# A change to a kernel

A Trainium2 kernel in raw Bass. Each change is traced through the code before it is run; then its result is given, and at the end why.

## The inputs

From the reference program:

~~~python
kernel_name = 'mk_macaron_d1_jaxref_r8_72c62c'
~~~

The reference program's inputs, by name, type and shape:

~~~text
L0_attn_x: float32 [4, 512, 256]
L0_attn_wq_codes: float32 [256, 2048]
L0_attn_wq_scales: float32 [8, 2048]
L0_attn_bq: float32 [2048]
L0_attn_wk_codes: float32 [256, 2048]
L0_attn_wk_scales: float32 [8, 2048]
L0_attn_bk: float32 [2048]
L0_attn_wv_codes: float32 [256, 2048]
L0_attn_wv_scales: float32 [8, 2048]
L0_attn_bv: float32 [2048]
L0_attn_wo_codes: float32 [2048, 256]
L0_attn_wo_scales: float32 [64, 256]
L0_attn_bo: float32 [256]
L0_ffn_router_w: float32 [16, 256]
L0_ffn_gate_w: float32 [16, 256, 128]
L0_ffn_up_w: float32 [16, 256, 128]
L0_ffn_down_w: float32 [16, 128, 256]
L0_ffn_shared_gate_w: float32 [256, 256]
L0_ffn_shared_up_w: float32 [256, 256]
L0_ffn_shared_down_w: float32 [256, 256]
~~~

## The kernel

This version passes the check below. Parts that the changes do not touch are left out, as marked.

~~~python
from contextlib import ExitStack
import concourse.bass as bass
from concourse import mybir
P = 128
F32 = mybir.dt.float32
F32R = mybir.dt.float32r
BF16 = mybir.dt.bfloat16
F16 = mybir.dt.float16
I32 = mybir.dt.int32
U32 = mybir.dt.uint32
ALU = mybir.AluOpType
ACT = mybir.ActivationFunctionType
# ... lines 13 to 16 left out
B, S, D = 4, 512, 256
NTOK = B * S
NT = NTOK // P
KT = D // P
H, HD = 16, 128
QB = S // P
NE, TOPK, FE, FS = 16, 2, 128, 256
HG = 4
NG = H // HG
UNITS = B * H
# ... lines 27 to 32 left out
REGION = NTOK + P
# ... lines 34 to 38 left out
W_SH = KT * 2 * FS + (FS // P) * D
W_EX = KT * 2 * FE + D
# ... lines 41 to 49 left out
PARTS_G = 4 * HG
# ... lines 51 to 66 left out
O_SH = O_XT + 2 * KT * NTOK
# ... lines 68 to 80 left out
        self.t, self.at = tensor, start
# ... lines 82 to 85 left out
class Steps:
    def __init__(self, eng, sem):
        self.eng, self.sem, self.n = eng, sem, 0
    def did(self, ins):
        ins.then_inc(self.sem, 1)
        self.n += 1
    def settle(self):
        self.eng.wait_ge(self.sem, self.n)
    def link(self, ins):
        self.did(ins)
        self.settle()
class Views:
    pass
SEMAPHORES = (
    "cst_in rw_in rw tri b_in bo_in bo bias w_hi w_lo e_in dv av pool_steps "
    "pre_in pre_mul pre_out "
    "rstd0 rstda rstd1 ve0 vea ve1 lnact xn_act0 xn_acta xn_act1 xn_dve0 xn_dvea xn_dve1 xn_pool1 "
    "xt0 xta xt1 xt_hi0 xt_hia xt_hi1 xt_lo0 xt_loa xt_lo1 "
    "lg0 lg1 lg_sb rk_sb l_read0 l_read1 hot0 hot1 e2 rank0 rank1 cnt pos0 pos1 posp "
# ... lines 105 to 108 left out
    "wprep q k v s o y q_hi q_lo k_hi k_lo v_hi v_lo max exp sums rsum p_a p_b cast_pool o_hi o_lo y_add sh_out sh_in"
).split()
def build(nc, t):
    with ExitStack() as ctx:
# ... lines 113 to 121 left out
        R = sb("R", [P, R_WORDS], F32R)
# ... lines 123 to 130 left out
        m.mv = sb("mv", [P, NT, 2])
        m.ln = sb("ln", [P, 2, 4, QB])
        m.rstd = sb("rstd", [P, 2, NT])
        m.rw = sb("rw", [P, KT, 2, NE], F32R)
# ... lines 135 to 153 left out
        m.bank = [ctx.enter_context(nc.psum_tensor(f"bank{i}", [P, 512], F32)) for i in range(8)]
# ... lines 155 to 159 left out
        m.xT = R[:, O_XT:O_SH].rearrange("p (l k n) -> p l k n", l=2, k=KT)
# ... lines 161 to 167 left out
        m.xsT = c.cut(2 * 2 * 2 * KT * P).rearrange("p (b l j n) -> p b l j n", b=2, l=2, j=2)
        m.hrT = c.cut(2 * 2 * 2 * P).rearrange("p (b l n) -> p b l n", b=2, l=2)
        c = Carver(R, O_Z)
        m.Wv = c.cut(2 * 2 * KT * HG * HD).rearrange("p (g l k n) -> p g l k n", g=2, l=2, k=KT)
        m.V = c.cut(2 * 2 * QB * HG * HD).rearrange("p (i l b n) -> p i l b n", i=2, l=2, b=QB)
        m.Wh = c.cut(HG * 3 * 2 * PART).rearrange("p (h a l n) -> p h a l n", h=HG, a=3, l=2)
# ... lines 174 to 183 left out
        m.xna = Yw[:, TOPK * QB * D:2 * TOPK * QB * D].rearrange("p (b t d) -> p b t d", b=2, t=QB)
# ... lines 185 to 190 left out
        m.rwT = Pw[:, 2 * P:2 * P + KT * NE].rearrange("p (k e) -> p k e", k=KT)
# ... lines 192 to 205 left out
        m.lg_sb = c.cut(2 * QB * NE)
        m.rk_sb = c.cut(QB * NE)
# ... lines 208 to 248 left out
def shared_banks(f, step):
    return (6, 0) if f == 0 and step < EARLY[0] else (0, 6)
def shared_place(m, f, k):
    if k < 2 * EARLY[f]:
        return m.sg_first[:, k % 2].rearrange("p (i d) -> p i d", i=2)
    return m.sg_later[:, k % 2]
LANDING = {(0, 0): 0, (0, 2): 2, (0, 3): 3, (1, 0): 0, (1, 1): 1}
def landing(m, f, b, k, i):
    if (f, b) in LANDING:
        q, half = LANDING[f, b], i % 2
        at = q * S + half * D
        return m.xT[:, k, i // 2, at:at + D].bitcast(F32)
    if (f, b) == (1, B - 1):
        return m.yx[:, k, i, :]
    return m.yb[:, 0, k, i, :]
def s_bank(m, qb):
    return m.bank[2 + qb]
def halves(a):
    return a.rearrange("p (i d) -> p i d", i=2)
def batch_of(u):
# ... lines 269 to 275 stand in the diff
END = {2: ("Ta", 1, 1), 3: ("V", 5), 4: ("V", 7), 6: ("Ta", 2, 1), 7: ("V", 9), 8: ("V", 11),
       10: ("Ta", 3, 1), 11: ("V", 13), 12: ("V", 15)}
END.update({t: ("V", t + 3) for t in range(13, 53)})
# ... lines 279 to 285 stand in the diff
CHOSEN = {59: 0, 62: 1}
RSTD = {u + 1: x for u, x in list(STATS.items()) + list(STATS_END.items())}
def weight_work():
    work = {1: [("o", 0, 0)], 2: [("o", 0, 1)], 3: [("o", 0, 2)], 4: [("o", 0, 3)]}
    for g in range(1, NG):
        first = 16 * g
        for hh in range(HG):
            at = 4 + hh // 2 if g == 1 else first - 8 + hh // 2
            work.setdefault(at, []).append(("v", g, hh))
        for hh in range(HG):
            work.setdefault(first - HG + hh, []).extend([("q", g, hh), ("k", g, hh)])
        for hh in range(HG):
            work.setdefault(first + max(0, hh - 1), []).append(("o", g, hh))
    return work
WEIGHTS_AT = weight_work()
FETCH_LAST = {1: (0, 1, 2), 2: (3, 4, 5), 3: (6, 7)}
BIAS_O = {18: (0,), 19: (1, 2), 20: (3,)}
# ... lines 303 to 306 left out
PIECES = 4
def part_of(kind, g, hh):
    return g * PARTS_G + {"v": hh, "q": HG + 2 * hh, "k": HG + 2 * hh + 1, "o": 3 * HG + hh}[kind]
# ... lines 310 to 313 left out
def sync_program(nc, sp, t, m, s):
# ... lines 315 to 323 left out
    sp.dma_start(m.rwT[:], t["router"].rearrange("p (k e) -> p k e", k=KT)).then_inc(s["rw_in"], 16)
# ... lines 325 to 332 left out
    def empty_piece(i):
        e, n = i // PIECES, P // PIECES
        r0, rows = e * REGION + i % PIECES * (REGION // PIECES), REGION // PIECES
        sp.dma_start(m.xs_dram[1][r0:r0 + rows, :].rearrange("(p a) d -> p (a d)", p=n),
# ... lines 337 to 339 left out
    def flip(u, half):
        sp.wait_ge(s["p_a"], QB * u + 2 * half + 2)
        sp.wait_ge(s["p_b"], QB * u + 2 * half + 2)
# ... lines 343 to 397 left out
    for n in range(4, 3 * HG):
# ... lines 399 to 404 left out
    for u in range(UNITS):
# ... lines 406 to 409 left out
        for kind, g, hh in WEIGHTS_AT.get(u + 1, ()):
            part(part_of(kind, g, hh))
        if u == 11:
            sp.wait_ge(s["comb0"], B)
            sp.wait_ge(s["xta"], KT * B)
# ... lines 415 to 429 left out
        if u == 61:
            sp.wait_ge(s["o"], UNITS - 4)
# ... lines 432 to 435 left out
    sp.wait_ge(s["cast_pool"], 8 * (UNITS - 1))
    sp.dma_start(m.sh_words, m.sh_dram).then_inc(s["sh_in"], 16)
    sp.wait_ge(s["k"], UNITS)
    sp.wait_ge(s["q"], UNITS)
    sp.wait_ge(s["y"], UNITS - 3)
    expert(8)
    sp.wait_ge(s["s"], 4 * UNITS)
    expert(12)
    sp.wait_ge(s["y"], UNITS - 2)
    expert(9)
    sp.wait_ge(s["o"], UNITS)
    for e in (13, 14, 15, 5, 6, 7):
        expert(e)
    sp.wait_ge(s["y"], UNITS - 1)
    expert(10)
    sp.wait_ge(s["y"], UNITS)
# ... lines 452 to 462 left out
def pool_program(nc, pool, m, s):
    rows_of = lambda q: m.rows[:, QB * q:QB * q + QB, :]
    def to_experts(f, q, k):
        for i in range(QB):
            n = QB * q + i
            nc.gpsimd.indirect_dma_start(
                out=m.xs_dram[f], out_offset=bass.IndirectOffsetOnAxis(ap=m.pos[:, k, n:n + 1], axis=0),
                in_=rows_of(q)[:, i, :], in_offset=None).then_inc(s["scat0" if q < QB - 1 else "scat_3"], 16)
# ... lines 471 to 487 left out
    for q in range(QB):
# ... lines 489 to 492 left out
        if q == QB - 1:
            pool.wait_ge(s["behind"], 1)
            pool.wait_ge(s["xt_hi0"], KT * QB)
# ... lines 496 to 499 left out
    st = Steps(pool, s["pool_steps"])
    pool.wait_ge(s["b_in"], 16)
    nc.gpsimd.tensor_scalar(m.bias[:, 0, :], m.bias[:, 0, :], SM_SCALE, None, ALU.mult).then_inc(s["bias"], 1)
    nc.gpsimd.tensor_scalar(m.bias[:, 2, :], m.bias[:, 2, :], P_SCALE, None, ALU.mult).then_inc(s["bias"], 1)
    values = [("v", 0, i) for i in range(HG)]
    others = [(a, 0, i) for i in range(HG) for a in "qk"]
    def scaled(kind, g, hh):
# ... lines 507 to 509 left out
        if kind == "q":
            st.link(nc.gpsimd.tensor_scalar(scales, scales, SM_SCALE, None, ALU.mult))
        st.link(nc.gpsimd.tensor_tensor(codes, codes, scales, ALU.mult))
    def halved(kind, g, hh):
        codes = m.raw[:, 0, part_of(kind, g, hh) % 4, :]
        if kind == "v":
            wait(pool, s["v"], 16 * g - 16)
            hi, lo = (m.Wv[:, g % 2, l, :, hh * HD:(hh + 1) * HD] for l in range(2))
            src = codes.rearrange("p (k n) -> p k n", k=KT)
# ... lines 519 to 556 left out
    for j in range(TOPK * QB):
        fetch(0, 1, j)
        if j < HG - 1:
            halved(*values[j + 1])
        else:
            weights(*others[j - HG + 1])
    stored(0, 2)
    pool.wait_ge(s["gu"], 6)
    for j in range(TOPK * QB):
        fetch(0, 2, j)
        if j < HG - 1:
            weights(*others[HG + 1 + j])
    def normalize(q):
        pool.wait_ge(s["rstd1"], q + 1)
        for i in range(QB * q, QB * q + QB):
            nc.gpsimd.tensor_scalar(m.rows[:, i, :], m.X[:, i, :], m.mv[:, i, 0:1], m.rstd[:, 0, i:i + 1],
                                    ALU.subtract, ALU.mult).then_inc(s["xn_pool1"], 1)
        pool.wait_ge(s["xn_pool1"], QB * (q + 1))
    rank = m.rk_sb.rearrange("p (t e) -> p t e", e=NE).unsqueeze(1).broadcast_to([P, TOPK, QB, NE])
    def positions(q):
        g, hot = nc.gpsimd, m.hot[:, q % 2]
        pool.wait_ge(s["rk_sb"], q + 1)
        st.link(g.tensor_tensor(hot, hot, rank, ALU.mult))
        for n in (8, 4, 2, 1):
            st.link(g.tensor_tensor(hot[:, :, :, 0:n], hot[:, :, :, 0:n], hot[:, :, :, n:2 * n], ALU.add))
        g.tensor_copy(m.pos[:, :, QB * q:QB * q + QB], hot[:, :, :, 0]).then_inc(s["posp"], 1)
    def place(q, k, i):
        n = QB * q + i
        nc.gpsimd.indirect_dma_start(
            out=m.xs_dram[1], out_offset=bass.IndirectOffsetOnAxis(ap=m.pos[:, k, n:n + 1], axis=0),
            in_=rows_of(q)[:, i, :], in_offset=None).then_inc(s["scat0" if q < QB - 1 else "scat_3"], 16)
# ... lines 588 to 590 left out
    for t in range(1, UNITS + 1):
# ... lines 592 to 599 left out
        for b in BIAS_O.get(t, ()):
# ... lines 601 to 604 left out
            nc.gpsimd.tensor_tensor(xb, xb, m.bo.unsqueeze(1).broadcast_to([P, QB, D]), ALU.add).then_inc(s["bo"], 1)
# ... lines 606 to 630 left out
    pool.wait_ge(s["y_add"], UNITS // 4)
    place(2, 0, 1)
    pool.wait_ge(s["xt_hi1"], KT * QB)
# ... lines 634 to 664 left out
def act_program(nc, act, t, m, s):
    X, bank = m.X, m.bank
    lnact = [0]
    def rstd(ph, q):
        ln = m.ln[:, q % 2]
        act.wait_ge(s[f"ve{ph}"], q + 1 - (ph == "a"))
        nc.scalar.activation(ln[:, 1, :], ln[:, 0, :], ACT.Ln).then_inc(s["lnact"], 1)
        lnact[0] += 1
        act.wait_ge(s["lnact"], lnact[0])
        nc.scalar.activation(ln[:, 1, :], ln[:, 1, :], ACT.Exp, scale=-0.5).then_inc(s["lnact"], 1)
        lnact[0] += 1
    def normalize(ph, q, dst, tiles):
        act.wait_ge(s[f"rstd{ph}"], q + 1)
        for i in tiles:
            nc.scalar.activation(dst[:, i, :], X[:, QB * q + i, :], ACT.Identity,
                                 bias=m.rstd[:, 1, QB * q + i:QB * q + i + 1],
                                 scale=m.rstd[:, 0, QB * q + i:QB * q + i + 1]).then_inc(s[f"xn_act{ph}"], 1)
    def xt_hi(ph, q, kt, bk):
        act.wait_ge(s[f"xt{ph}"], KT * q + kt + 1)
        if ph == "a" and q in (2, 3):
            act.wait_ge(s["comb0"], q + 1)
        nc.scalar.activation(m.xT[:, 0, kt, q * S:(q + 1) * S], bank[bk][:], ACT.Copy).then_inc(s[f"xt_hi{ph}"], 1)
    rows_of = lambda q: m.rows[:, QB * q:QB * q + QB, :]
    split = iter(range(NCHUNK))
    def split_hi(count):
        for _, c in zip(range(count), split):
            act.wait_ge(m.staged[c % STAGES], 16 * (c // STAGES + 1))
            nc.scalar.activation(chunk_place(m, c)[0], m.stg[c % STAGES], ACT.Copy).then_inc(s["w_hi"], 1)
# ... lines 693 to 696 left out
    def shared_hi(f, k):
        act.wait_ge(s["h"], 2 * QB * f + k + 1)
        wait(act, s["dn"], 2 * QB * f + 2 * (k // 2))
        nc.scalar.activation(halves(m.hT[:, k % 2, 0, :]), shared_place(m, f, k), ACT.Copy).then_inc(s["h_hi"], 1)
    def tiles(f):
        for p in range(-1, NPAIR + 2):
            if p + 1 < NPAIR:
# ... lines 704 to 706 left out
                nc.scalar.activation(m.xsT[:, b, 0].rearrange("p j n -> p (j n)"), bank[b][:], ACT.Copy)\
# ... lines 708 to 714 left out
            if 0 <= p - 1 < NPAIR:
# ... lines 716 to 718 left out
                nc.scalar.activation(m.hrT[:, b, 0, :], bank[4 + b][:, 0:2 * P], ACT.Copy)\
                    .then_inc(s["r_hhi"], 1)
            if 0 <= p - 2:
# ... lines 722 to 724 left out
                nc.scalar.activation(m.dnb[:, b], bank[6 + p % 2][:], ACT.Copy).then_inc(s["r_ev"], 1)
# ... lines 726 to 728 left out
    def xt_his(ph, q, bk):
        for kt in range(KT):
            xt_hi(ph, q, kt, bk + kt)
    nc.scalar.preload_act_table_set("natural_log_exp_and_others")
    rstd(0, 0)
    normalize(0, 0, rows_of(0), (0, 1))
    act.wait_ge(s["rw_in"], 16)
    nc.scalar.activation(m.rw[:, :, 0, :], m.rwT[:], ACT.Copy).then_inc(s["rw"], 1)
    xt_his(0, 0, 0)
    rstd(0, 1)
    for r0 in range(2 * FIRST_RUN * P, NR * P, REGION):
        r1 = min(r0 + REGION, NR * P)
        nc.scalar.dma_start(m.y_tiles[r0:r1, :].rearrange("(p a) d -> p (a d)", p=P),
                            t["empty"][:, 0:(r1 - r0) // P * D]).then_inc(s["blank"], 16)
    normalize(0, 1, rows_of(1), range(QB))
    xt_his(0, 1, 0)
    rstd(0, 2)
    split_hi(3)
    normalize(0, 2, rows_of(2), range(QB))
    xt_his(0, 2, 0)
    rstd(0, 3)
    normalize(0, 3, rows_of(3), range(QB))
# ... lines 751 to 762 left out
    tiles(0)
    xna = lambda b: m.xna[:, b % 2]
# ... lines 765 to 768 left out
    normalize("a", 0, xna(0), (2, 3))
# ... lines 770 to 778 left out
    def v_hi(n, bk=0):
        act.wait_ge(s["v"], n + 1)
        wait(act, s["o"], 4 * (n // 4) - 4)
        nc.scalar.activation(m.V[:, n // 4 % 2, 0, n % 4, :], bank[bk][:], ACT.Copy).then_inc(s["v_hi"], 1)
    def qk_hi(bk, dst, name, u, which):
        h = HG * group_of(u) + u % HG
        act.wait_ge(s[name], u + 1)
        wait(act, s["s"], 4 * u)
        nc.scalar.activation(dst[:, 0, :], bank[bk][:], ACT.Identity, bias=m.bias[:, which, h:h + 1],
                             scale=1.0).then_inc(s[f"{name}_hi"], 1)
    def exp_(u, qb):
        act.wait_ge(s["max"], 4 * u + (qb + 1))
        wait(act, s["rsum"], 2 * (u - 1) + qb // 2 + 1)
        nc.scalar.activation(s_bank(m, qb)[:], s_bank(m, qb)[:], ACT.Exp, bias=m.mx[:, qb:qb + 1], scale=1.0,
                             accum_out=m.sm[:, qb:qb + 1]).then_inc(s["exp"], 1)
    def scaled(u, half):
        done = 4 * u + 2 * half + 2
        pair = slice(2 * half, 2 * half + 2)
        act.wait_ge(s["exp"], done)
        nc.scalar.activation(m.sm[:, pair], m.sm[:, pair], ACT.Copy, scale=1.0 / P_SCALE).then_inc(s["sums"], 1)
    def p_a(u, qb):
        act.wait_ge(s["rsum"], 2 * u + qb // 2 + 1)
        wait(act, m.flipped[qb // 2], 16 * u)
        nc.scalar.activation(m.planes[:, qb, 0, :], s_bank(m, qb)[:], ACT.Copy, scale=m.ri[:, qb:qb + 1])\
            .then_inc(s["p_a"], 1)
    def o_hi(u):
        h = HG * group_of(u) + u % HG
        act.wait_ge(s["o"], u + 1)
# ... lines 807 to 826 stand in the diff
    v_hi(0, 0)
    v_hi(1, 1)
    exp_(0, 0)
    exp_(0, 1)
    scaled(0, 0)
    p_a(0, 0)
    p_a(0, 1)
    exp_(0, 2)
    exp_(0, 3)
    scaled(0, 1)
    qk_hi(1, m.qT, "q", 1, 0)
    p_a(0, 2)
    p_a(0, 3)
# ... lines 840 to 859 stand in the diff
            exp_(u, 2)
            exp_(u, 3)
            scaled(u, 1)
        if u + 1 < UNITS:
            qk_hi(0, m.kT, "k", u + 1, 1)
# ... lines 865 to 877 stand in the diff
    shared(1, 0)
    shared_hi(1, 0)
    shared(1, 1)
    shared_hi(1, 1)
    shared(1, 2)
    choice_weights(1)
    shared(1, 3)
    shared_hi(1, 2)
    shared_hi(1, 3)
    tiles(1)
    for k in range(2 * EARLY[1], 2 * QB):
        shared(1, k)
        shared_hi(1, k)
def dve_program(nc, dve, m, s):
    X, bank = m.X, m.bank
    v_ = nc.vector
    st = Steps(dve, s["dv"])
    te3 = lambda a: a.rearrange("p (t e) -> p t e", e=NE)
    def block_statistics(q, i):
        st.did(v_.bn_stats(m.stats[:, i, :], X[:, QB * q + i, :]))
    def statistics(ph, q):
# ... lines 899 to 901 left out
    def all_blocks(q):
        st.settle()
        for i in range(QB):
            st.did(v_.bn_aggr(m.mv[:, QB * q + i, :], m.stats[:, i, :]))
        st.settle()
    def variance(ph, q):
        v_.tensor_scalar(m.ln[:, q % 2, 0, :], m.mv[:, QB * q:QB * q + QB, 1], LN_EPS, None, ALU.add)\
            .then_inc(s[f"ve{ph}"], 1)
    lnact = [0]
    def rstd(ph, q):
        ve, r0, a, b = (m.ln[:, q % 2, i, :] for i in range(4))
        tiles = slice(QB * q, QB * q + QB)
        lnact[0] += 2
        dve.wait_ge(s["lnact"], lnact[0])
        dve.wait_ge(s[f"ve{ph}"], q + 1 - (ph == "a"))
        st.link(v_.scalar_tensor_tensor(out=a, in0=ve, scalar=-0.5, in1=r0, op0=ALU.mult, op1=ALU.mult))
        st.link(v_.tensor_tensor(b, a, r0, ALU.mult))
# ... lines 919 to 924 stand in the diff
        st.link(v_.tensor_scalar(ve, m.mv[:, tiles, 1], LN_EPS, None, ALU.add))
        st.link(v_.tensor_scalar(a.bitcast(I32), ve.bitcast(I32), 1, None, ALU.logical_shift_right))
        st.link(v_.tensor_scalar(r0.bitcast(I32), a.bitcast(I32), -1.0, ROOT_SEED, ALU.mult, ALU.add))
        for new in (r0, r0, m.rstd[:, 0, tiles]):
            st.link(v_.scalar_tensor_tensor(out=a, in0=ve, scalar=-0.5, in1=r0, op0=ALU.mult, op1=ALU.mult))
            st.link(v_.tensor_tensor(b, a, r0, ALU.mult))
            st.link(v_.scalar_tensor_tensor(out=new, in0=b, scalar=1.5, in1=r0, op0=ALU.add, op1=ALU.mult))
        v_.scalar_tensor_tensor(out=m.rstd[:, 1, tiles], in0=m.mv[:, tiles, 0], scalar=-1.0,
                                in1=m.rstd[:, 0, tiles], op0=ALU.mult, op1=ALU.mult).then_inc(s[f"rstd{ph}"], 1)
    def normalize(ph, q, dst, tiles):
        for i in tiles:
            n = QB * q + i
            v_.tensor_scalar(dst[:, i, :], X[:, n, :], m.mv[:, n, 0:1], m.rstd[:, 0, n:n + 1],
                             ALU.subtract, ALU.mult).then_inc(s[f"xn_dve{ph}"], 1)
    def xt_lo(ph, q, kt, bk):
        dve.wait_ge(s[f"xt_hi{ph}"], KT * q + kt + 1)
        part = m.xT[:, :, kt, q * S:(q + 1) * S]
        v_.tensor_tensor(part[:, 1], bank[bk][:], part[:, 0].bitcast(F32), ALU.subtract)\
            .then_inc(s[f"xt_lo{ph}"], 1)
# ... lines 944 to 953 left out
    def best_two(f, q, L):
        if f == 1 and q < 2:
            dve.wait_ge(s["lg_sb"], q + 1)
# ... lines 957 to 960 left out
        for i in range(QB):
            st.did(v_.max(m.top[:, i, :], m.lg[:, i, :]))
    def marked(f, q):
# ... lines 964 to 966 left out
        st.settle()
        for i in range(QB):
            st.did(v_.max_index(m.idx[:, i, :], m.top[:, i, :], m.lg[:, i, :]))
        st.did(v_.tensor_tensor(m.dl[:, 0, QB * q:QB * q + QB], m.top[:, :, 1], m.top[:, :, 0], ALU.subtract))
        st.settle()
        best = m.idx[:, :, 0:TOPK].rearrange("p t k -> p k t").unsqueeze(3).broadcast_to([P, TOPK, QB, NE])
        st.link(v_.tensor_tensor(hot, iota, best, ALU.is_equal))
        v_.tensor_tensor(m.A[:, 1 + QB * q:1 + QB * q + QB, :], hot[:, 0], hot[:, 1], ALU.add)\
            .then_inc(s[f"hot{f}"], 1)
    def positions(f, q, rank):
        hot = m.hot[:, q % 2]
        dve.wait_ge(s[f"rank{f}"], q + 1)
        st.link(v_.tensor_tensor(hot, hot, rank.unsqueeze(1).broadcast_to([P, TOPK, QB, NE]), ALU.mult))
# ... lines 980 to 985 left out
    def counted(f, cnt):
        dve.wait_ge(s["cnt"], f + 1)
        for q in (2, 3):
            st.did(v_.reduce_sum(count[:, q, :], cnt[:, 0:QB * (q + 1), :].rearrange("p t e -> p e t"), AX_X))
        st.settle()
    def behind():
        st.link(v_.scalar_tensor_tensor(out=m.own, in0=m.iota, scalar=c1[:, C_FILL:C_FILL + 1],
                                        in1=count[:, QB - 1, :], op0=ALU.is_equal, op1=ALU.mult))
        st.link(v_.reduce_sum(m.tt[:, 0:1], m.own, AX_X))
        v_.tensor_scalar(m.fill[:], m.tt[:, 0:1], c1[:, C_FILL + 1:C_FILL + 2], float(D), ALU.add, ALU.mult)\
            .then_inc(s["behind"], 1)
    def shifts():
        at = ahead
        st.link(v_.tensor_tensor(at, cum, length, ALU.subtract))
        st.link(v_.scalar_tensor_tensor(out=at, in0=at, scalar=float(P), in1=m.begin[:, 0:SEG], op0=ALU.mult,
                                        op1=ALU.subtract))
        last = SEG - NE
        st.did(v_.tensor_copy(m.shift[:, 0:1], at[:, 0:1]))
        st.did(v_.tensor_tensor(m.shift[:, 1:NE], at[:, 1:NE], at[:, last:SEG - 1], ALU.subtract))
        st.did(v_.tensor_tensor(m.shift[:, NE:SEG], at[:, NE:SEG], at[:, 0:last], ALU.subtract))
    def needs(f, cnt):
        flat = m.hot[:].rearrange("p a b c d -> p (a b c d)")
        cube = [P, B, RUNS, NE]
        for q in range(2):
            st.did(v_.reduce_sum(count[:, q, :], cnt[:, 0:QB * (q + 1), :].rearrange("p t e -> p e t"), AX_X))
        st.settle()
        st.link(v_.tensor_tensor(count, count, base.unsqueeze(1).broadcast_to([P, B, NE]), ALU.add))
# ... lines 1013 to 1016 left out
        st.link(v_.tensor_tensor(ends, ends, cum.unsqueeze(1).broadcast_to([P, B, SEG]), ALU.mult))
# ... lines 1018 to 1023 left out
        v_.tensor_scalar(m.need[:], stores[0:1, :], 16.0, float(PUT_F * f), ALU.mult, ALU.add).then_inc(s["need"], 1)
    def in_tiles(f, k, q):
        tokens = slice(QB * q, QB * q + QB)
# ... lines 1027 to 1031 left out
        st.settle()
# ... lines 1033 to 1035 left out
        st.link(v_.tensor_tensor(over, over, m.shift[:].unsqueeze(1).broadcast_to([P, QB, SEG]), ALU.mult))
        st.link(v_.reduce_sum(m.skipped, over, AX_X))
        v_.tensor_tensor(m.gpos[:, k, tokens], m.pos[:, k, tokens], m.skipped, ALU.add).then_inc(s["gpos"], 1)
    def tables(f):
        past, off = m.tt[:, 0:1], m.tt[:, 1:2]
        st.did(v_.tensor_copy(m.upto[:, 0], count[:, 2]))
        st.link(v_.tensor_scalar(m.upto[:, 1:3], count[:, 2:4], float(P - 1), None, ALU.add))
        st.link(v_.tensor_scalar(m.upto, m.upto, 7, None, ALU.logical_shift_right))
        st.did(v_.scalar_tensor_tensor(out=by_run(m.begin[:, 0:SEG])[:, 1:RUNS], in0=m.upto[:, 0:RUNS - 1], scalar=float(P),
                                       in1=base.unsqueeze(1).broadcast_to([P, RUNS - 1, NE]), op0=ALU.mult, op1=ALU.add))
        st.did(v_.tensor_copy(length[:, 0:NE], m.upto[:, 0]))
        st.link(v_.tensor_tensor(by_run(length)[:, 1:RUNS], m.upto[:, 1:RUNS], m.upto[:, 0:RUNS - 1], ALU.subtract))
        st.did(v_.tensor_tensor_scan(cum, m.one[:, 0:SEG], length, 0.0, ALU.mult, ALU.add))
        st.link(v_.tensor_tensor(ahead, m.begin[:, 1:SEG + 1], m.begin[:, 0:SEG], ALU.subtract))
        st.link(v_.scalar_tensor_tensor(out=ahead, in0=length, scalar=float(-P), in1=ahead, op0=ALU.mult, op1=ALU.add))
        st.link(v_.tensor_scalar(m.shift, cum, c1[:, C_T:C_T + 1], None, ALU.is_le))
        st.did(v_.reduce_sum(past, m.shift, AX_X))
        st.link(v_.tensor_tensor(ahead, m.shift, ahead, ALU.mult))
        st.link(v_.reduce_sum(m.tt[:, 3:4], ahead, AX_X))
        v_.tensor_scalar(off, m.tt[:, 3:4], c1[:, C_T + 1:C_T + 2], float(SPARE), ALU.add, ALU.min)\
# ... lines 1056 to 1058 left out
        at = TABLE[0]
        v_.tensor_copy(m.toff[:], bank[2][0:1, at:at + NPAIR]).then_inc(s[f"toff{f}"], 1)
        v_.tensor_copy(m.words[:], bank[2][0:1, at + NPAIR:TABLE[1]]).then_inc(s[f"toff{f}"], 1)
    def choice_weights(f):
        e2, a = m.dl[:, 1, :], m.dl[:, 2, :]
        dve.wait_ge(s["e2"], f + 1)
        st.link(v_.tensor_scalar(a, e2, 2.0, 2.0, ALU.mult, ALU.add))
        st.link(v_.reciprocal(m.wt[:, 0, :], a))
        st.link(v_.tensor_tensor(m.wt[:, 1, :], m.wt[:, 0, :], e2, ALU.mult))
# ... lines 1068 to 1070 left out
    def shared_mul(f, k):
        dve.wait_ge(s["silu"], 2 * QB * f + k + 1)
        sg = shared_place(m, f, k)
        v_.tensor_tensor(sg, halves(bank[shared_banks(f, k // 2)[0] + k % 2][:]), sg, ALU.mult).then_inc(s["h"], 1)
# ... lines 1075 to 1079 left out
    def shared_add(f, step):
        for i in range(2):
            dve.wait_ge(s["dn"], 2 * QB * f + 2 * step + i + 1)
            x2 = X[:, QB * step + 2 * i:QB * step + 2 * i + 2, :].rearrange("p t d -> p (t d)")
            v_.scalar_tensor_tensor(out=x2, in0=bank[shared_banks(f, step)[1] + i][:], scalar=0.5, in1=x2, op0=ALU.mult, op1=ALU.add)\
                .then_inc(s["x_add"], 1)
    def tiles(f):
        for p in range(-1, NPAIR + 1):
# ... lines 1088 to 1095 left out
            if 0 <= p < NPAIR:
# ... lines 1097 to 1099 left out
                v_.tensor_tensor(m.hr[:, b], up, m.hr[:, b], ALU.mult).then_inc(s["r_h"], 1)
# ... lines 1101 to 1111 left out
    def combine_block(f, b, k, i):
        if i == 0:
# ... lines 1114 to 1116 left out
            st.settle()
        n = QB * b + i
        ins = v_.scalar_tensor_tensor(out=X[:, n, :], in0=landing(m, f, b, k, i), scalar=m.wt[:, k, n:n + 1],
                                      in1=X[:, n, :], op0=ALU.mult, op1=ALU.add)
        if f == 1 and k == 1 and i % 2 == 1:
            ins.then_inc(s["comb1"], 1)
        elif f == 0 and k == 1 and i == QB - 1:
            ins.then_inc(s["comb0"], 1)
        else:
            st.did(ins)
    def combine_half(f, b, k):
        for i in range(QB):
            combine_block(f, b, k, i)
    def combined(b):
        dve.wait_ge(s["comb0"], b + 1)
        st.settle()
    def xt_los(ph, q, bk):
        for kt in range(KT):
            xt_lo(ph, q, kt, bk + kt)
# ... lines 1136 to 1139 left out
    st.did(v_.memset(m.A[:, 0, :], 0.0))
# ... lines 1141 to 1143 left out
    rstd("0", 0)
# ... lines 1145 to 1152 left out
    rstd("0", 1)
    dve.wait_ge(s["cst_in"], 32)
    st.link(v_.tensor_copy(m.A[0:1, 0, :], m.cst[0:1, C_S:C_S + NE]))
    st.did(v_.tensor_copy(m.tri[:], m.tri_one[:, 0:P]))
    v_.tensor_copy(m.one[:], m.tri_one[:, P:2 * P]).then_inc(s["tri"], 1)
    st.did(v_.tensor_copy(m.begin, c1[:, C_S:C_S + SEG + 1]))
# ... lines 1159 to 1164 left out
    rstd("0", 2)
# ... lines 1166 to 1172 left out
    rstd("0", 3)
# ... lines 1174 to 1195 left out
    tiles(0)
    xna = lambda b: m.xna[:, b % 2]
# ... lines 1198 to 1204 left out
    normalize("a", 0, xna(0), (0, 1))
# ... lines 1206 to 1208 left out
    combine_half(0, 1, 0)
# ... lines 1210 to 1215 left out
    def v_lo(n, bk=0):
        dve.wait_ge(s["v_hi"], n + 1)
        par = n // 4 % 2
        v_.tensor_tensor(m.V[:, par, 1, n % 4, :], bank[bk][:], m.V[:, par, 0, n % 4, :].bitcast(F32), ALU.subtract)\
            .then_inc(s["v_lo"], 1)
    def bias_lo(bk, dst, name, u, which):
        h = HG * group_of(u) + u % HG
        dve.wait_ge(s[f"{name}_hi"], u + 1)
        v_.scalar_tensor_tensor(out=dst[:, 1, :], in0=bank[bk][:], scalar=m.bias[:, which, h:h + 1],
                                in1=dst[:, 0, :].bitcast(F32), op0=ALU.add, op1=ALU.subtract)\
# ... lines 1226 to 1230 left out
    def rsum(u, half):
        done = 4 * u + 2 * half + 2
        pair = slice(2 * half, 2 * half + 2)
        dve.wait_ge(s["sums"], 2 * u + half + 1)
        wait(dve, s["p_a"], done - 4)
        wait(dve, s["p_b"], done - 4)
        v_.reciprocal(m.ri[:, pair], m.sm[:, pair]).then_inc(s["rsum"], 1)
    def p_b(u, qb):
        dve.wait_ge(s["p_a"], 4 * u + (qb + 1))
        wait(dve, m.flipped[qb // 2], 16 * u)
        v_.scalar_tensor_tensor(out=m.planes[:, qb, 1, :], in0=s_bank(m, qb)[:], scalar=m.ri[:, qb:qb + 1],
                                in1=m.planes[:, qb, 0, :], op0=ALU.mult, op1=ALU.subtract).then_inc(s["p_b"], 1)
    def y_add(it):
        b = it % B
        dve.wait_ge(s["y"], 4 * it + 4)
        if B <= it < 2 * B:
            dve.wait_ge(s["bo"], b + 1)
        for i in range(2):
            x2 = X[:, QB * b + 2 * i:QB * b + 2 * i + 2, :].rearrange("p t d -> p (t d)")
            ins = v_.scalar_tensor_tensor(out=x2, in0=bank[6 + i][:], scalar=1.0 / P_SCALE, in1=x2,
                                          op0=ALU.mult, op1=ALU.add)
# ... lines 1252 to 1263 stand in the diff
            if ph == "a":
                combined(q)
            else:
                dve.wait_ge(s["y_add"], 13 + q)
                st.settle()
        block_statistics(q, i)
        if i == QB - 1:
            all_blocks(q)
            variance(ph, q)
    def between(u, point):
        if u in COMBINE:
            combine_block(0, *COMBINE[u], point)
        if u in STATS:
            block_taken(u, point)
        if point == 2 and u in CHOOSE:
            best_two(1, CHOOSE[u], lg4(m.lg_sb))
        if point == 2 and u in CHOSEN:
            marked(1, CHOSEN[u])
    dve.wait_ge(s["bias"], 2)
    bias_lo(2, m.kT, "k", 0, 1)
    bias_lo(3, m.qT, "q", 0, 0)
# ... lines 1285 to 1292 stand in the diff
    shared_add(0, 3)
    p_b(0, 0)
    rsum(0, 1)
    p_b(0, 1)
    bias_lo(1, m.qT, "q", 1, 0)
# ... lines 1298 to 1308 stand in the diff
        if u < UNITS:
# ... lines 1310 to 1338 stand in the diff
            y_add(u // 4 - 1)
        if u in STATS_END:
            ph, q = STATS_END[u]
            dve.wait_ge(s["y_add"], 13 + q)
            st.settle()
            statistics(ph, q)
            variance(ph, q)
        if u == UNITS:
            choose(1, 2, lg4(bank[3][:, 0:2 * QB * NE]))
    positions(1, 2, K0)
    y_add(UNITS // 4 - 1)
    dve.wait_ge(s["y_add"], UNITS // 4)
    st.settle()
    statistics("1", 3)
    variance("1", 3)
    rstd("1", 3)
    dve.wait_ge(s["rstd1"], QB)
# ... lines 1356 to 1372 left out
    tiles(1)
    shared_h(1, 4)
    combine_half(1, 1, 0)
    shared_h(1, 5)
    combine_half(1, 1, 1)
    shared_h(1, 6)
    shared_add(1, 2)
    combine_half(1, 2, 0)
    shared_h(1, 7)
    combine_half(1, 2, 1)
    combine_half(1, 3, 0)
    combine_half(1, 3, 1)
    dve.wait_ge(s["comb1"], 2 * B)
    st.settle()
# ... lines 1387 to 1394 left out
def pe_program(nc, pe, m, s):
    bank, xT, ident = m.bank, m.xT, m.ident
    def transposed(ph, q, kt, bk, src):
        for i in range(QB):
            last = nc.tensor.transpose(bank[bk][:, i * P:(i + 1) * P], src[:, i, kt * P:(kt + 1) * P], ident)
        last.then_inc(s[f"xt{ph}"], 1)
    rows_of = lambda q: m.rows[:, QB * q:QB * q + QB, :]
    xna = lambda b: m.xna[:, b % 2]
    def logits(f, q, out):
        n = 2 * NE
        for kt in range(KT):
            pe.wait_ge(s[f"xt_lo{f}"], KT * q + kt + 1)
            both, hi = m.rw[:, kt].rearrange("p l e -> p (l e)"), m.rw[:, kt, 0, :]
            for i in range(QB):
                tok = slice(q * S + i * P, q * S + (i + 1) * P)
                if kt == 0:
                    nc.tensor.matmul(out[:, i * n:(i + 1) * n], xT[:, 0, kt, tok], both, start=i == 0, stop=False)
                nc.tensor.matmul(out[:, i * n:i * n + NE], xT[:, 1, kt, tok], hi, start=False, stop=False)
                if kt > 0:
                    last = nc.tensor.matmul(out[:, i * n:(i + 1) * n], xT[:, 0, kt, tok], both, start=False,
                                            stop=i == QB - 1)
        last.then_inc(s[f"lg{f}"], 1)
    def ranks(f, q, out):
        pe.wait_ge(s[f"hot{f}"], q + 1)
        flat = m.A[:].rearrange("p t e -> p (t e)")
        at = (1 + QB * q) * NE
        nc.tensor.matmul(out, m.tri[:], flat[:, at:at + 64], start=True, stop=False)
        for back in range(QB * q + QB, 1, -1):
            a = max(0, back - 1 - QB * q) * NE
            nc.tensor.matmul(out[:, a:64], m.one[:], flat[:, at - back * NE + a:at - back * NE + 64],
                             start=False, stop=False)
        nc.tensor.matmul(out, m.one[:], flat[:, at - NE:at - NE + 64], start=False, stop=True)\
            .then_inc(s[f"rank{f}"], 1)
# ... lines 1428 to 1432 left out
        at, row = TABLE[0], m.cst[:, C_ROW:C_ROW + NPAIR + WORDS]
# ... lines 1434 to 1436 left out
    Wg = [m.Wsh[:, l, 0:W_SH - 2 * D].rearrange("p (k g n) -> p k g n", k=KT, g=2) for l in range(2)]
    Wd = [m.Wsh[:, l, W_SH - 2 * D:W_SH].rearrange("p (j n) -> p j n", j=2) for l in range(2)]
    def gate_up(f, k):
        step, j = k // 2, k % 2
        wait(pe, s["h"], 2 * QB * f + k - 1)
        tok = slice(step * S, (step + 1) * S)
        for g, out in ((0, bank[4 + j]), (1, bank[shared_banks(f, step)[0] + j])):
            last = product(nc, out[:], [(Wg[0][:, kt, g, j * P:(j + 1) * P], Wg[1][:, kt, g, j * P:(j + 1) * P],
                                         xT[:, 0, kt, tok], xT[:, 1, kt, tok]) for kt in range(KT)])
        last.then_inc(s["gu"], 1)
    def down(f, step):
        pe.wait_ge(s["h_lo"], 2 * QB * f + step * 2 + 2)
        for i in range(2):
            wait(pe, s["x_add"], 2 * QB * f + 2 * (step - 1) + i + 1)
            for qb in (2 * i, 2 * i + 1):
                tok = slice(qb * P, (qb + 1) * P)
                last = product(nc, bank[shared_banks(f, step)[1] + i][:, (qb % 2) * D:(qb % 2 + 1) * D],
# ... lines 1454 to 1461 left out
    def tiles(f, word):
        def expert(tile):
            return pe.snap((word[tile // 4] >> (6 * (tile % 4))) & (NE - 1), min_val=0, max_val=NE - 1)
        for p in range(-1, NPAIR + 2):
            if p + 1 < NPAIR:
# ... lines 1467 to 1469 left out
                for j in range(2):
                    i = 2 * (p + 1) + j
                    for kt in range(KT):
                        at = (j * KT + kt) * P
                        last = nc.tensor.transpose(bank[b][:, at:at + P], m.rows[:, i % NT, kt * P:(kt + 1) * P], ident)
                last.then_inc(s["r_xt"], 1)
            if 0 <= p < NPAIR:
# ... lines 1477 to 1480 left out
                elif p == 0:
# ... lines 1482 to 1484 left out
                for j in range(2):
                    gu = [[m.We[:, bass.ds(es[j], 1), l, kt * 2 * FE:(kt + 1) * 2 * FE].rearrange("p a n -> p (a n)")
                           for l in range(2)] for kt in range(KT)]
                    last = product(nc, bank[2 + b][:, j * 2 * FE:(j + 1) * 2 * FE],
                                   [(m.xsT[:, b, 0, j, kt * P:(kt + 1) * P], m.xsT[:, b, 1, j, kt * P:(kt + 1) * P],
                                     gu[kt][0], gu[kt][1]) for kt in range(KT)])
# ... lines 1491 to 1498 left out
            if 0 <= p - 2:
# ... lines 1500 to 1505 left out
                for j in range(2):
                    dw = [m.We[:, bass.ds(es[j], 1), l, KT * 2 * FE:W_EX].rearrange("p a n -> p (a n)")
# ... lines 1508 to 1515 left out
    def first(q):
        pe.wait_ge(s["xn_act0"], QB * (q + 1) - 2)
        pe.wait_ge(s["xn_dve0"], 2)
        for kt in range(KT):
            wait(pe, s["xt_lo0"], KT * (q - 1) + kt + 1)
            transposed("0", q, kt, kt, rows_of(q))
    def first_logits(q):
        wait(pe, s["l_read0"], q)
        logits(0, q, L0)
    def first_ranks(q):
        wait(pe, s["pos0"], q)
        ranks(0, q, K0)
# ... lines 1528 to 1550 left out
    tiles(0, word)
# ... lines 1552 to 1560 left out
    for kt in range(KT):
        transposed("a", 0, kt, 2 + kt, xna(0))
    down(0, 2)
    gate_up(0, 7)
    def proj(u, which, bk, name):
        b, hh = batch_of(u), u % HG
        w_ = m.Wh[:, hh, which].rearrange("p l (k n) -> p l k n", k=KT)
        tok = slice(b * S, (b + 1) * S)
        product(nc, bank[bk][:], [(w_[:, 0, kt, :], w_[:, 1, kt, :], xT[:, 0, kt, tok], xT[:, 1, kt, tok])
                                  for kt in range(KT)]).then_inc(s[name], 1)
    def v_block(n, bk=0):
        it, jb = n // 4, n % 4
        pe.wait_ge(s["wprep"], (it // B) * PARTS_G + HG)
        pe.wait_ge(s["xt_loa"], KT * (it % B) + KT)
        tok = slice((it % B) * S + jb * P, (it % B) * S + (jb + 1) * P)
        par = (it // B) % 2
        product(nc, bank[bk][:], [(xT[:, 0, kt, tok], xT[:, 1, kt, tok], m.Wv[:, par, 0, kt, :], m.Wv[:, par, 1, kt, :])
                                  for kt in range(KT)]).then_inc(s["v"], 1)
    def scores(u, qb):
        wait(pe, s["p_b"], 4 * (u - 1) + qb + 1)
        q = slice(qb * P, (qb + 1) * P)
        product(nc, s_bank(m, qb)[:], [(m.qT[:, 0, q], m.qT[:, 1, q], m.kT[:, 0, :], m.kT[:, 1, :])])\
            .then_inc(s["s"], 1)
    def pv(u, kb):
        pe.wait_ge(s["cast_pool"], 8 * u + 2 * kb + 2)
        hh, par = u % HG, (u // HG) % 2
        vh, vl = (m.V[:, par, l, kb, hh * HD:(hh + 1) * HD] for l in range(2))
        ph, pl = m.PT[:, 0, kb, :], m.PT[:, 1, kb, :]
        nc.tensor.matmul(bank[1][:], vh, ph, start=(kb == 0), stop=False)
        nc.tensor.matmul(bank[1][:], vh, pl, start=False, stop=False)
        ins = nc.tensor.matmul(bank[1][:], vl, ph, start=False, stop=(kb == QB - 1))
        if kb == QB - 1:
            ins.then_inc(s["o"], 1)
    def out_proj(u):
        hh = u % HG
        pe.wait_ge(s["wprep"], part_of("o", group_of(u), hh) + 1)
        pe.wait_ge(s["o_lo"], u + 1)
        if hh == 0:
            wait(pe, s["y_add"], u // 4)
        wh, wl = (m.Wh[:, hh, 2, l, :] for l in range(2))
        for qb in range(QB):
            out = bank[6 + qb // 2][:, (qb % 2) * D:(qb % 2 + 1) * D]
            oh, ol = (m.oT[:, l, qb * P:(qb + 1) * P] for l in range(2))
            nc.tensor.matmul(out, oh, wh, start=(hh == 0 and qb % 2 == 0), stop=False)
# ... lines 1605 to 1626 stand in the diff
            pe.wait_ge(s["k_lo"], at[0] + 1)
        elif kind == "V":
            pe.wait_ge(s["v_lo"], at[0] + 1)
        elif kind in ("Ta", "T1"):
            pe.wait_ge(s["xt_lo" + kind[1]], KT * at[0] + at[1] + 1)
        elif kind == "L1":
            pe.wait_ge(s["lg_sb"], at[0] + 1)
        else:
# ... lines 1635 to 1640 stand in the diff
    proj(0, 0, 3, "q")
    pe.wait_ge(s["h"], 2 * QB)
    v_block(0, 0)
    v_block(1, 1)
    down(0, 3)
    pe.wait_ge(s["k_lo"], 1)
    pe.wait_ge(s["q_lo"], 1)
    for qb in range(QB):
        scores(0, qb)
    prepared(1)
    pe.wait_ge(s["v_lo"], 2)
    proj(1, 0, 1, "q")
    proj(1, 1, 0, "k")
# ... lines 1654 to 1673 stand in the diff
            proj(u + 1, 0, 1, "q")
            read(held[0])
            proj(u + 1, 1, 0, "k")
# ... lines 1677 to 1682 stand in the diff
        if u + 1 < UNITS:
            pe.wait_ge(s["q_lo"], u + 2)
        if u <= UNITS:
            pe.wait_ge(s["v_lo"], 4 * ((u - 1) // 4) + 4)
            for kb in range(QB):
                pv(u - 1, kb)
        if u in END:
            in_bank_0(END[u])
    pe.wait_ge(s["l_read1"], 3)
    ranks(1, 2, K0)
    out_proj(UNITS - 1)
    pe.wait_ge(s["sh_in"], 16)
    gate_up(1, 0)
    gate_up(1, 1)
    pe.wait_ge(s["xn_act1"], 2)
    pe.wait_ge(s["xn_dve1"], 2)
    transposed("1", 3, 0, 2, rows_of(3))
    pe.wait_ge(s["pos1"], 1)
    transposed("1", 3, 1, 3, rows_of(3))
    logits(1, 3, L0)
    gate_up(1, 2)
    gate_up(1, 3)
    ranks(1, 3, K0)
    pe.wait_ge(s["l_read1"], QB)
    counts(1, CNT)
    pe.wait_ge(s["y_add"], UNITS // 4)
# ... lines 1709 to 1712 left out
    tiles(1, word)
# ... lines 1714 to 1735 left out
def kernel(**inputs):
# ... lines 1737 to 1749 left out
    def part(kind, h):
# ... lines 1751 to 1753 left out
        return (rows(cd[:, h * HD:(h + 1) * HD]).reshape(P, -1),
                sc[:, h * HD:(h + 1) * HD].reshape(KT, 4, HD).transpose(1, 0, 2).reshape(4, -1))
    parts = []
    for g in range(NG):
        parts += [part("v", HG * g + i) for i in range(HG)]
        parts += [part(k, HG * g + i) for i in range(HG) for k in "qk"]
        parts += [part("o", HG * g + i) for i in range(HG)]
    arrays = {
# ... lines 1762 to 1768 left out
        "attn_bias": np.concatenate([w[k].reshape(H, HD).T for k in ("bq", "bk", "bv")], -1),
# ... lines 1770 to 1779 left out
~~~

## The check

Each version is built for the chip and then run in the instruction-level simulator with its race detector on. The run must end, and the outputs must be finite and agree with the reference within bounds. A version can fail by a data race, a semaphore race, a deadlock, NaN or inf, wrong values, a read of memory that it has not written, or a refusal by the build. The simulator fills memory that was never written with NaN and refuses most reads of bytes that still belong to an earlier tile.

## Change 1, to the kernel above

~~~diff
--- before.py
+++ after.py
@@ -269,7 +269,7 @@
     return (u // HG) % B
 def group_of(u):
     return u // (HG * B)
-MIDDLE = {2: ("Ta", 1, 0), 3: ("V", 4), 4: ("V", 6), 6: ("Ta", 2, 0), 7: ("V", 8), 8: ("V", 10),
+LATE = {2: ("Ta", 1, 0), 3: ("V", 4), 4: ("V", 6), 6: ("Ta", 2, 0), 7: ("V", 8), 8: ("V", 10),
           10: ("Ta", 3, 0), 11: ("V", 12), 12: ("V", 14),
           53: ("V", 56), 54: ("V", 58), 56: ("T1", 0, 1), 57: ("V", 60), 58: ("V", 62), 60: ("R1", 0),
           61: ("L1", 1), 63: ("R1", 1)}
@@ -279,7 +279,7 @@
 END.update({53: ("V", 57), 54: ("V", 59), 55: ("T1", 0, 0), 56: ("L1", 0), 57: ("V", 61), 58: ("V", 63),
             59: ("T1", 1, 0), 60: ("T1", 1, 1), 62: ("T1", 2, 0), 63: ("T1", 2, 1)})
 PERIODS = UNITS + 2
-COMBINE = {1: (2, 0), 2: (2, 1), 5: (3, 0), 6: (3, 1)}
+COMBINE = {2: (2, 0), 3: (2, 1), 6: (3, 0), 7: (3, 1)}
 STATS = {0: ("a", 1), 4: ("a", 2), 8: ("a", 3), 54: ("1", 0), 58: ("1", 1)}
 STATS_END = {61: ("1", 2)}
 CHOOSE = {57: 0, 61: 1}
@@ -807,20 +807,20 @@
         wait(act, s["y"], u)
         nc.scalar.activation(m.oT[:, 0, :], bank[1][:], ACT.Identity, bias=m.bias[:, 2, h:h + 1],
                              scale=1.0).then_inc(s["o_hi"], 1)
-    def extra(event):
+    def extra(event, bk):
         kind, *at = event
         if kind == "V":
-            v_hi(*at)
+            v_hi(*at, bk)
         elif kind in ("Ta", "T1"):
-            xt_hi(kind[1], *at, 0)
+            xt_hi(kind[1], *at, bk)
         elif kind == "L1":
             act.wait_ge(s["lg1"], at[0] + 1)
             wait(act, s["l_read1"], at[0])
-            nc.scalar.activation(m.lg_sb, bank[0][:, 0:2 * QB * NE], ACT.Copy).then_inc(s["lg_sb"], 1)
+            nc.scalar.activation(m.lg_sb, bank[bk][:, 0:2 * QB * NE], ACT.Copy).then_inc(s["lg_sb"], 1)
         else:
             act.wait_ge(s["rank1"], at[0] + 1)
             wait(act, s["posp"], at[0])
-            nc.scalar.activation(m.rk_sb, bank[0][:, 0:QB * NE], ACT.Copy).then_inc(s["rk_sb"], 1)
+            nc.scalar.activation(m.rk_sb, bank[bk][:, 0:QB * NE], ACT.Copy).then_inc(s["rk_sb"], 1)
     act.wait_ge(s["bias"], 2)
     qk_hi(2, m.kT, "k", 0, 1)
     qk_hi(3, m.qT, "q", 0, 0)
@@ -840,20 +840,20 @@
     qk_hi(0, m.kT, "k", 1, 1)
     v_hi(2, 6)
     v_hi(3, 7)
-    rstd(*STATS[0])
     for u in range(1, PERIODS):
         if u >= 2:
             o_hi(u - 2)
         if u - 1 in END:
-            extra(END[u - 1])
+            extra(END[u - 1], 0)
         if u < UNITS:
             exp_(u, 0)
             exp_(u, 1)
             scaled(u, 0)
+        if u in RSTD:
+            rstd(*RSTD[u])
+        if u < UNITS:
             p_a(u, 0)
             p_a(u, 1)
-        if u in MIDDLE:
-            extra(MIDDLE[u])
         if u + 1 < UNITS:
             qk_hi(1, m.qT, "q", u + 1, 0)
         if u < UNITS:
@@ -865,13 +865,11 @@
         if u < UNITS:
             p_a(u, 2)
             p_a(u, 3)
+        if u in LATE:
+            extra(LATE[u], 2)
         if u in RSTD and RSTD[u][0] == "a":
             b = RSTD[u][1]
             normalize("a", b, xna(b), range(QB))
-        if u in STATS:
-            rstd(*STATS[u])
-        if u in STATS_END:
-            rstd(*STATS_END[u])
     rstd("1", 3)
     normalize("1", 3, rows_of(3), (2, 3))
     xt_his("1", 3, 2)
@@ -919,6 +917,26 @@
         st.link(v_.scalar_tensor_tensor(out=m.rstd[:, 0, tiles], in0=b, scalar=1.5, in1=r0, op0=ALU.add, op1=ALU.mult))
         v_.scalar_tensor_tensor(out=m.rstd[:, 1, tiles], in0=m.mv[:, tiles, 0], scalar=-1.0,
                                 in1=m.rstd[:, 0, tiles], op0=ALU.mult, op1=ALU.mult).then_inc(s[f"rstd{ph}"], 1)
+    def rstd_step(u, step):
+        if u not in RSTD:
+            return
+        ph, q = RSTD[u]
+        ve, r0, a, b = (m.ln[:, q % 2, i, :] for i in range(4))
+        tiles = slice(QB * q, QB * q + QB)
+        if step == 0:
+            lnact[0] += 2
+            dve.wait_ge(s["lnact"], lnact[0])
+            st.did(v_.scalar_tensor_tensor(out=a, in0=ve, scalar=-0.5, in1=r0, op0=ALU.mult, op1=ALU.mult))
+        elif step == 1:
+            st.settle()
+            st.did(v_.tensor_tensor(b, a, r0, ALU.mult))
+        elif step == 2:
+            st.settle()
+            st.did(v_.scalar_tensor_tensor(out=m.rstd[:, 0, tiles], in0=b, scalar=1.5, in1=r0, op0=ALU.add, op1=ALU.mult))
+        else:
+            st.settle()
+            v_.scalar_tensor_tensor(out=m.rstd[:, 1, tiles], in0=m.mv[:, tiles, 0], scalar=-1.0,
+                                    in1=m.rstd[:, 0, tiles], op0=ALU.mult, op1=ALU.mult).then_inc(s[f"rstd{ph}"], 1)
     def root(ph, q):
         ve, r0, a, b = (m.ln[:, q % 2, i, :] for i in range(4))
         tiles = slice(QB * q, QB * q + QB)
@@ -1252,12 +1270,12 @@
             if i == 0:
                 st.did(ins)
         ins.then_inc(s["y_add"], 1)
-    def extra(event):
+    def extra(event, bk):
         kind, *at = event
         if kind == "V":
-            v_lo(*at)
+            v_lo(*at, bk)
         elif kind in ("Ta", "T1"):
-            xt_lo(kind[1], *at, 0)
+            xt_lo(kind[1], *at, bk)
     def block_taken(u, i):
         ph, q = STATS[u]
         if i == 0:
@@ -1285,8 +1303,11 @@
     shared_add(0, 2)
     v_lo(0, 0)
     v_lo(1, 1)
+    combine_half(0, 1, 1)
     max_(0, 0)
     max_(0, 1)
+    block_taken(0, 0)
+    block_taken(0, 1)
     rsum(0, 0)
     max_(0, 2)
     max_(0, 3)
@@ -1298,11 +1319,10 @@
     p_b(0, 2)
     p_b(0, 3)
     bias_lo(0, m.kT, "k", 1, 1)
-    combine_half(0, 1, 1)
     v_lo(2, 6)
     v_lo(3, 7)
-    for i in range(QB):
-        block_taken(0, i)
+    block_taken(0, 2)
+    block_taken(0, 3)
     for u in range(1, PERIODS):
         if u >= 2:
             bias_lo(1, m.oT, "o", u - 2, 2)
@@ -1310,29 +1330,30 @@
             max_(u, 0)
             max_(u, 1)
         if u - 1 in END:
-            extra(END[u - 1])
+            extra(END[u - 1], 0)
         if u < UNITS:
             rsum(u, 0)
-        if u in RSTD:
-            rstd(*RSTD[u])
-        if u < UNITS:
             max_(u, 2)
             max_(u, 3)
             p_b(u, 0)
-        if u in MIDDLE:
-            extra(MIDDLE[u])
+        rstd_step(u, 0)
         if u + 1 < UNITS:
             bias_lo(1, m.qT, "q", u + 1, 0)
+        rstd_step(u, 1)
         if u < UNITS:
             p_b(u, 1)
             rsum(u, 1)
+        rstd_step(u, 2)
         if u + 1 < UNITS:
             bias_lo(0, m.kT, "k", u + 1, 1)
+        rstd_step(u, 3)
         if u < UNITS:
             between(u, 0)
             p_b(u, 2)
             between(u, 1)
             p_b(u, 3)
+            if u in LATE:
+                extra(LATE[u], 2)
             between(u, 2)
             between(u, 3)
         if 5 <= u < UNITS and u % 4 == 1:
@@ -1605,22 +1626,22 @@
             nc.tensor.matmul(out, oh, wl, start=False, stop=False)
             ins = nc.tensor.matmul(out, ol, wh, start=False, stop=(hh == HG - 1 and qb % 2 == 1))
         ins.then_inc(s["y"], 1)
-    def extra(event):
+    def extra(event, bk):
         kind, *at = event
         if kind == "V":
-            v_block(*at)
+            v_block(*at, bk)
         elif kind == "Ta":
             b, kt = at
             pe.wait_ge(s["xn_acta"], 2 + QB * b)
-            transposed("a", b, kt, 0, xna(b))
+            transposed("a", b, kt, bk, xna(b))
         elif kind == "T1":
             q, kt = at
             pe.wait_ge(s["xn_pool1"], QB * (q + 1))
-            transposed("1", q, kt, 0, rows_of(q))
+            transposed("1", q, kt, bk, rows_of(q))
         elif kind == "L1":
-            logits(1, at[0], bank[0][:, 0:2 * QB * NE])
+            logits(1, at[0], bank[bk][:, 0:2 * QB * NE])
         else:
-            ranks(1, at[0], bank[0][:, 0:QB * NE])
+            ranks(1, at[0], bank[bk][:, 0:QB * NE])
     def read(event):
         kind, *at = event
         if kind == "K":
@@ -1635,6 +1656,8 @@
             pe.wait_ge(s["rk_sb"], at[0] + 1)
     def prepared(u):
         pe.wait_ge(s["wprep"], part_of("k", group_of(u), u % HG) + 1)
+        if group_of(u) == 0:
+            pe.wait_ge(s["xt_loa"], KT * (batch_of(u) + 1))
     prepared(0)
     pe.wait_ge(s["xt_loa"], KT)
     proj(0, 1, 2, "k")
@@ -1654,20 +1677,19 @@
     pe.wait_ge(s["x_add"], 2 * QB)
     v_block(2, 6)
     v_block(3, 7)
-    pe.wait_ge(s["v_lo"], HG)
     held = [("K", 1)]
     def in_bank_0(event):
         read(held[0])
-        extra(event)
+        extra(event, 0)
         held[0] = event
     for u in range(1, PERIODS):
+        if u - 1 in LATE:
+            read(LATE[u - 1])
         if u < UNITS:
             pe.wait_ge(s["k_lo"], u + 1)
             pe.wait_ge(s["q_lo"], u + 1)
             for qb in range(QB):
                 scores(u, qb)
-        if u in MIDDLE:
-            in_bank_0(MIDDLE[u])
         if u + 1 < UNITS:
             prepared(u + 1)
             wait(pe, s["o_lo"], u - 1)
@@ -1677,6 +1699,9 @@
             held[0] = ("K", u + 1)
         if 2 <= u <= UNITS:
             out_proj(u - 2)
+        if u in LATE:
+            pe.wait_ge(s["p_b"], 4 * u + 1)
+            extra(LATE[u], 2)
         if u == UNITS:
             pe.wait_ge(s["p_b"], 4 * UNITS)
             logits(1, 2, bank[3][:, 0:2 * QB * NE])
~~~

### Trace

1. The hunks, in order.
- `MIDDLE` becomes `LATE`, same entries. `COMBINE` moves from periods 1, 2, 5, 6 to 2, 3, 6, 7.
- ACT: `extra` takes a bank. `rstd` moves to `RSTD[u]`, before `p_a(u, 0)`. LATE events come after `p_a(u, 3)`, from bank 2.
- DVE: new `rstd_step`, four steps on `m.ln`, `m.rstd`, semaphore `lnact`. `extra` takes a bank.
- DVE prologue: `combine_half(0, 1, 1)` and two `block_taken(0, ·)` move before `rsum(0, 0)`. In the loop, the steps are spread out and LATE follows `p_b(u, 3)`.
- PE: `extra` takes a bank. `prepared` also waits `xt_loa` for group 0. The wait `v_lo >= HG` goes. LATE writes bank 2 after `p_b >= 4u+1`, and `read(LATE[u - 1])` precedes `scores`.

2. Bank 2 is `s_bank(m, 0)`. Can a LATE write meet a reader of the scores? At u=3 PE waits `p_b >= 13`, which is `p_b(3, 0)`. That instruction followed `dve.wait_ge(s["p_a"], 4 * u + (qb + 1))`, so `p_a(3, 0)` is complete; exp and max of block 0 precede it in the data chain. All readers are finished, so no PSUM collision arises at this write.

3. Can `scores(u+1, 0)` overwrite an event that is still being read? At u=4 `read(LATE[3])` waits `v_lo >= 5`, the last reader of V 4. For Ta it is `xt_lo`, for L1 `lg_sb`, for R1 `rk_sb`, whose single reader is ACT. At u=64 `read(LATE[63])` waits `rk_sb >= 2`. Each is a completion increment of the last reader.

4. Do counts keep one order on the three engines? V 4 is LATE[3] and V 5 is END[3]. PE issues LATE before pv and END in period 3. ACT takes LATE[3] at the end of period 3 and END[3] in period 4 after `o_hi`; DVE likewise. At 53 and 54: V 56, 57, 58, 59. T1: END[55] is (0,0), LATE[56] is (0,1), END[59] and END[60] are (1,0), (1,1). L1 is END[56], then LATE[61]; R1 is 60, 63. The orders agree.

5. Bank 0 without the middle events. In period u PE does q in bank 1, then `read(held[0])` for END[u-1], then k in bank 0; `held` becomes K u+1, and END[u] reads that. At u=63 no k is projected, so held stays END[62] = T1 (2,0), read by `xt_lo1 >= 5` before END[63]. In period 64 `logits(1, 2, ...)` waits `xt_lo1` up to 6 before `gate_up(1, 0)` reuses bank 0. This closes.

6. Removed wait `v_lo >= HG`: banks 6 and 7 hold v_block(2) and (3). Their next write in this section is `out_proj(0)` in period 2. `pv(0)` in period 1 waits `v_lo >= 4`. Banks 0 and 1 were released by `v_lo >= 2` before `proj(1, ...)`. The wait that remains covers it.

7. The added `xt_loa` wait: could it block for ever? At u=3 `prepared(4)` needs `xt_loa >= 4`, that is Ta(1,0) from LATE[2] and Ta(1,1) from END[2]. DVE does END[2] in period 3 after `max_(3, 1)`, which needs scores(3), already issued. ACT does it after `o_hi(1)`, which needs pv(1) of period 2. The same holds at u=7 (END[6]) and u=11 (END[10]). No cycle.

8. PE's new wait on `p_b(u, 0)`: DVE first runs o of u-2, maxes, END[u-1] and rsum, none of which needs the later part of PE period u. ACT reaches `p_a(u, 0)` after exp, scaled and perhaps rstd. `p_b` also waits `m.flipped[0] >= 16u`, the flip of u-1. The body of `flip` after its `p_a`/`p_b` waits is left out; its printed waits are satisfied by period u-1. Then DVE at LATE waits ACT, which waits PE's event; PE's event needs `xt_loa`, `wprep`, `xn_acta` or pool rows, all produced earlier. For LATE[61], `logits` needs `xt_lo1 >= 4`, given by END[60] early in DVE period 61; `best_two` at point 2 then waits `lg_sb >= 2`, which ACT supplies at the end of 61 without needing DVE again. It closes.

9. `rstd_step` omits the `ve` wait. Is `ve` ordered? ACT's `rstd` waits `ve`, then raises `lnact` twice; step 0 waits both, so DVE's own variance write is ordered through ACT. Steps 1, 2, 3 each begin with `st.settle()` after the preceding `st.did`, which meets the Trainium skill's VectorE warning that DRAIN does not make a same-engine read-after-write safe. In total 8 `lnact` come from the first phase, then +2 per entry at 1, 5, 9, 55, 59, 62, in the same order on both engines. Any phase-a first root goes through code that both programs leave in place.

10. Does ACT's moved `rstd` deadlock? At u=1 it needs variance("a",1), issued by `block_taken(0, 3)` before the DVE loop. At u=62 it needs variance("1",2) from the end of DVE period 61. ACT normalizes batch 1 at the end of period 1 on `rstda >= 2`; step 3 lies before `between(1, 0)`. No LATE entry falls in 1, 5 or 9. PE waits `xn_acta >= 6` in period 2. Good.

11. Slot reuse of `m.ln`: q%2 gives slot 1 at 1, 0 at 5, 1 at 9, 0 at 55, 1 at 59, 0 at 62. Each next variance into a slot follows `all_blocks` or a settle well after step 2, and the ACT writes follow that variance's increment. Nothing overlaps.

12. COMBINE one period later. Batch 2 finishes in period 3; STATS[4] starts with `combined(2)`, `comb0 >= 3`. Batch 3 finishes in 7, STATS[8] follows. The landing data lies in xT of q=2, 3; ACT's `xt_hi` waits `comb0 >= q+1` at LATE[6] and LATE[10]. Sync waits `comb0 >= B` at u=11. Each `combine_block` with i=0 settles, so the k=1 add sees k=0.

13. Prologue move: `combine_half(0, 1, 1)` before `max_(0, 0)` waits on fetches for batch 1. Pool fetches all eight with weight parts between, and its printed lines there wait on nothing of DVE's attention. The wait itself (lines 1114 to 1116) is left out. `block_taken(0, 0)` then runs `combined(1)`, `comb0 >= 2`, and a settle. `shared_add(0, 3)`, later, touches X tiles 12 to 15, not tiles 4 to 7. Order holds.

14. Pool's `normalize(0)` waits `rstd1 >= 1`, now raised after k bias of unit 56 in DVE period 55. PE's proj(56) precedes pv(54) and END[55], so it does not need Pool's cast of unit 54; `p_b(55, ·)` needs the flip of 54. The Pool position of `normalize` is left out, so this path is only closed as far as printed. Unit 62 has the same form. `positions(0)` waits `rk_sb >= 1`, now at the end of ACT period 60, again needing only earlier flips.

15. V buffers: V 8 in LATE[7] waits `o >= 4`, V 12 in LATE[11] `o >= 8`, V 56 in LATE[53] `o >= 52`, all raised by pv in earlier periods. `pv(4)` waits `v_lo >= 8`, given by END[4] early in DVE period 5.

16. No fault was met. The riskiest new access is the LATE write into bank 2 between `p_b(u, 0)` and `scores(u+1, 0)`; `pe.wait_ge(s["p_b"], 4 * u + 1)` and `read(LATE[u - 1])` close it. The residual risk is a deadlock through Pool or sync waits that are not printed. The forecast is a pass.

Verdict before the run: it passes the check (chance of passing: 85 in 100).

### Result

The version passed the check. It also gave the right result on a Trainium2 chip.

## Why change 1 passed

A near version failed with a data race:

~~~text
RaceCondition: Single-core race (core 0)
READ(R) without proper synchronization with prior op WRITE(R) which is Activation instruction #221, but this READ is only synchronized with Activation instructions through #220.
Prior Instruction I-4984 : ACT Activation wait:S[xta]>=4 out=[dt.float32r@R_set+2560:[[38912, 128], [1, 512]]] in=[dt.float32@bank0_set:[[512, 128], [1, 512]], 0, 1, 0] func=ActivationFunctionType.Copy  update:S[xt_hia]++1
[cut]
~~~

From that version to this one:

~~~diff
--- before.py
+++ after.py
@@ -1657,4 +1657,6 @@
     def prepared(u):
         pe.wait_ge(s["wprep"], part_of("k", group_of(u), u % HG) + 1)
+        if group_of(u) == 0:
+            pe.wait_ge(s["xt_loa"], KT * (batch_of(u) + 1))
     prepared(0)
     pe.wait_ge(s["xt_loa"], KT)
~~~

The easiest place to break was the projection of a batch's first unit, which reads `xT` columns that other engines have only just written.

Before the change, `in_bank_0(MIDDLE[3])` ran ahead of `proj(4, 0, 1, "q")`. It first read `held[0]`, then END[2] = `("Ta", 1, 1)`, so PE waited `xt_loa >= 4`. `v_block(4)` repeated that wait.

Change 1 moves V 4 behind the projections. At u=3 `read(LATE[2])` gives only `xt_loa >= 3`, and `read(held[0])` stands after the q projection. `proj(4, 0, ...)` would then read the `kt=1` half of batch 1 with nothing ordering it after ACT.

The added line in `prepared`, `pe.wait_ge(s["xt_loa"], KT * (batch_of(u) + 1))`, asks for 4 before either projection.

The near version lacks exactly that wait. Its message names the prior write: the ACT copy from bank0 with `wait:S[xta]>=4` and update `xt_hia`, which is `xt_hi("a", 1, 1, 0)`. The cut message does not name the reader; likely it is the q projection of unit 4.

The rule comes from the message and agrees with the Trainium skill's architecture page: engines run in parallel and are ordered only through semaphores.

The trace in hindsight. Steps 2, 3 and 7 carried the pass, but the deciding risk was only half reached. Step 7 treats the added `xt_loa` wait purely as "could it block for ever?" and never asks which read needs it. Step 5 even sets down the order that matters, q projection, then `read(held[0])`, then k, but checks only bank 0. Step 16 ranks "the LATE write into bank 2" as riskiest; the near run shows that the `xT` read was unprotected without the added wait.

The recounted waits and periods agree with the code; 

Steps 8, 13 and 14 rest on left-out `flip`, fetch and Pool lines. The pass settles their deadlock doubts.

To carry over. When an event is moved behind another instruction on its engine, list every wait the event carried and check which instructions now ahead of it read that data, here the q projection of a batch's first unit.
